# A change to a kernel

A Trainium2 kernel in raw Bass. Each change is traced through the code before it is run; then its result is given, and at the end why.

## The inputs

From the reference program:

~~~python
kernel_name = 'mk_xattn_ffn_d1_seqx_r8_2634f3'
~~~

The reference program's inputs, by name, type and shape:

~~~text
x: float32 [32, 56, 256]
ctx_2048: float32 [32, 1500, 256]
mask_BxS2_bf1: bool [32, 1500]
L0_xattn_Wq: float32 [256, 256]
L0_xattn_Wk: float32 [256, 64]
L0_xattn_Wv: float32 [256, 64]
L0_xattn_Wo: float32 [256, 256]
L0_ffn_gate_w: float32 [256, 32]
L0_ffn_wg: float32 [32, 256, 96]
L0_ffn_wu: float32 [32, 256, 96]
L0_ffn_wd: float32 [32, 96, 256]
L0_ffn_sg: float32 [256, 192]
L0_ffn_su: float32 [256, 192]
L0_ffn_sd: float32 [192, 256]
~~~

## The kernel

This version passes the check below. Parts that the changes do not touch are left out, as marked.

~~~python
from contextlib import ExitStack
import numpy as np
import concourse.bass as bass
from concourse import mybir
F32 = mybir.dt.float32
BF16 = mybir.dt.bfloat16
U8 = mybir.dt.uint8
F32R = mybir.dt.float32r
ALU = mybir.AluOpType
ACT = mybir.ActivationFunctionType
AX_X = mybir.AxisListType.X
B, NQ, D = 32, 56, 256
NK = 1500
G, J, DH = 4, 4, 16
H = G * J
T = B * NQ
NT = T // 128
BLK = 448
NBLK = T // BLK
E, TOPK, FE, FS = 32, 6, 96, 192
HID = E * FE + FS
NH = -(-HID // 128)
HP = NH * 128
EPS = 1e-5
THIRD = [(0, 512), (512, 512), (1024, NK - 1024)]
CHUNK = [(c, min(128, NK - c)) for c in range(0, NK, 128)]
NC = len(CHUNK)
QH = H * NQ
TQ = 2 * NQ
NU = 3 * 2 * G
def batch_order():
    cost = {"st": 36, "pv": 41, "kv": 86, "vt": 22, "last": 41, "mx": 15, "qb": 0, "o": 0}
    work = []
    for c in range(NC):
        if c == NC - 1:
            work.append(("mx",))
        work.append(("st", c))
        if c == 0:
            work += [("last",), ("o", 0), ("vt", 2)]
        if c in (2, 3, 4):
            work.append(("o", c - 1))
        if c == 5:
            work.append(("qb",))
        if c in KV_STEPS:
            work.append(("kv", KV_STEPS.index(c), 0))
        if c:
            work.append(("pv", c - 1))
        if c in KV_STEPS:
            work.append(("kv", KV_STEPS.index(c), 1))
        if c in (4, 8):
            work.append(("vt", c // 4 - 1))
    last = sum(cost[w[0]] for w in work) - UNITS_END
    order, done, n = [], 0, 0
    for w in work:
        order.append(w)
        done += cost[w[0]]
        burst = 0
        while n < NU and burst < UNITS_BURST and done >= UNITS_BEGIN + (last - UNITS_BEGIN) * n / (NU - 1):
            order.append(("u", n))
            n += 1
            burst += 1
    assert n == NU
    return order
UNITS_BEGIN, UNITS_END, UNITS_BURST = 80, 330, 2
KV_STEPS = (2, 6, 10)
ORDER = batch_order()
NBAND = 6
BANDS = NBAND * DH
EXTRA = BANDS
MASKROW = EXTRA + 12
ROWS = MASKROW + 1
MASKED = -2.0 ** 100
VSTEPS = [1, 2, 4]
UP = list(range(16, 32)) * 2
CREDIT = 2
def _dram_in(nc, name, shape, dt):
    return nc.dram_tensor(name, shape, dt, kind="ExternalInput").ap()
def build(nc, x_nat, x_tr, ctx_tr, mask, w_q, w_kv, w_o, gate_w, w_moe, c_ident, c_identb, c_krows,
          c_qrows, c_sel, out_tr):
    ctx = ExitStack()
    with ctx:
        def sb(name, shape, dt, scope=ctx):
            return scope.enter_context(nc.sbuf_tensor(name, shape, dt))
        def sem(name):
            return ctx.enter_context(nc.semaphore(name))
        ident = sb("ident", [128, 128], F32)
        identb = sb("identb", [128, 128], BF16)
        wq = sb("wq", [128, 2, D], F32)
        wkv = sb("wkv", [128, 2, 128], F32)
        wo = sb("wo", [128, J, D], F32)
        gate = sb("gate", [128, 2, E], F32)
        resid = sb("resid", [128, 2, T], F32)
# ... lines 93 to 100 left out
        att = ExitStack()
        qst = sb("qst", [ROWS, H, T], BF16, att)
        kvin = [sb(f"kvin{p}", [128, 2, NK], F32, att) for p in range(2)]
        kst = [sb(f"kst{p}", [ROWS, G, NK], BF16, att) for p in range(2)]
        kvf = [sb(f"kvf{p}", [128, 512], F32, att) for p in range(2)]
        kparts = [sb(f"kparts{p}", [64, 3, 512], BF16, att) for p in range(2)]
# ... lines 107 to 109 left out
        qs = [sb(f"qs{p}", [ROWS, QH], BF16, att) for p in range(2)]
        qb = [sb(f"qb{p}", [ROWS, QH], BF16, att) for p in range(2)]
        zero = sb("zero", [ROWS, 1], BF16, att)
# ... lines 113 to 115 left out
        nparts = sb("nparts", [TQ, 2 * G, 3], BF16, att)
        maskin = probs[0][:, :].bitcast(U8)[0:B, 0:NK]
        maskb = probs[1][:, :].bitcast(BF16)[0:B, 0:NK]
        qparts = sb("qparts", [128, 3, T], BF16, att)
        qf = [sb(f"qf{p}", [128, BLK], F32, att) for p in range(2)]
        qres = sb("qres", [128, BLK], F32, att)
        ssum, srec = (qf[p][:, 0:224] for p in range(2))
        attn_flat = attn[:, :, :].rearrange("p j t -> p (j t)")
        xnat = attn_flat[:, 0:NT * D].rearrange("p (n d) -> p n d", d=D)
        xnT = attn_flat[:, NT * D:NT * D + 2 * T].rearrange("p (h t) -> p h t", h=2)
        att.close()
        wmoe = sb("wmoe", [128, NH, 6, 128], F32)
        assert NH * 6 * 128 * 4 <= H * T * 2 + 2 * 2 * NK * 4
        x1nat, x2T = xnat, xnT
# ... lines 130 to 146 left out
        stp = [ctx.enter_context(nc.psum_tensor(f"stp{p}", [128, 2, 512], F32)) for p in range(2)]
        sbk = [ctx.enter_context(nc.psum_tensor(f"sbk{p}", [128, 512], F32)) for p in range(2)]
        obk = ctx.enter_context(nc.psum_tensor("obk", [128, 512], F32))
        misc = ctx.enter_context(nc.psum_tensor("misc", [128, 512], F32))
        sbkb = sbk[0][:, :].bitcast(BF16)
        qbank = [stp[0][:, 0, :], stp[0][:, 1, :], stp[1][:, 0, :], stp[1][:, 1, :]]
        k_parts = nc.dram_tensor("k_parts", (2, NBAND, DH * G, NK), BF16, kind="Internal").ap()
        q_parts = nc.dram_tensor("q_parts", (2, NBAND, 128, T), BF16, kind="Internal").ap()
        mask_bias = nc.dram_tensor("mask_bias", (B, NK), BF16, kind="Internal").ap()
        x_in = sem("x_in")
        small_in = sem("small_in")
        mask_in = sem("mask_in")
        rows_in = sem("rows_in")
        mask_cut = sem("mask_cut")
        mask_out = sem("mask_out")
# ... lines 162 to 165 left out
        xn_done = sem("xn_done")
        xt_ready = sem("xt_ready")
        xt_done = sem("xt_done")
        q_ready = sem("q_ready")
        q_out = sem("q_out")
        q_cut = sem("q_cut")
        qw_done = sem("qw_done")
        qst_in = sem("qst_in")
        kvin_in = [sem("kvin_in0"), sem("kvin_in1")]
        kv_ready = sem("kv_ready")
        kv_out = sem("kv_out")
        k_cut = sem("k_cut")
        kw_done = sem("kw_done")
        kst_in = [sem(f"kst_in{t}") for t in range(3)]
        vt_ready = sem("vt_ready")
        v_done = sem("v_done")
        s_ready = sem("s_ready")
# ... lines 183 to 185 left out
        qs_done = sem("qs_done")
        qb_done = sem("qb_done")
        qmax_done = sem("qmax_done")
        st_ready = sem("st_ready")
# ... lines 190 to 203 left out
        NWP = 4
        WP = [(n * NH // NWP, (n + 1) * NH // NWP) for n in range(NWP)]
# ... lines 206 to 214 left out
        out_done = sem("out_done")
        out_sent = sem("out_sent")
        block = ctx.enter_context(nc.Block())
        def over_batches(eng, part):
            part(-2, -1, 0, now=False, nxt=False, kv=True, end=False)
            part(-1, -1, 1, now=False, nxt=True, kv=True, end=False)
            part(0, 0, 0, now=True, nxt=True, kv=True, end=False)
            part(1, 0, 1, now=True, nxt=True, kv=True, end=True)
            with eng.Fori(1, B // 2 - 1) as i:
                for p in range(2):
                    part(2 * i + p, i, p, now=True, nxt=True, kv=True, end=True)
            part(B - 2, B // 2 - 1, 0, now=True, nxt=True, kv=False, end=True)
            part(B - 1, B // 2 - 1, 1, now=True, nxt=False, kv=False, end=True)
            part(B, B // 2, 0, now=False, nxt=False, kv=False, end=True)
        def included(now, nxt, kv, end):
            has = {"st": now, "pv": now, "u": nxt, "qb": nxt, "mx": nxt, "kv": kv, "last": end, "o": end}
            return [w for w in ORDER if (nxt if w == ("vt", 2) else kv if w[0] == "vt" else has[w[0]])]
        def wait_weights(eng, k):
            for n, (a, _) in enumerate(WP):
                if k == a:
                    eng.wait_ge(w_in[n], 16)
        @block.sync
        def _(sync):
            sync.dma_start(xnat, x_nat.rearrange("(n p) d -> p n d", p=128)).then_inc(x_in, 16)
            for dst, src in [(ident[:, :], c_ident), (identb[:, :], c_identb),
                             (wq[:, :, :], w_q.rearrange("(h p) n -> p h n", p=128)),
                             (wkv[:, :, :], w_kv.rearrange("(h p) n -> p h n", p=128)),
                             (wo[:, :, :], w_o), (gate[:, :, :], gate_w.rearrange("(h p) n -> p h n", p=128)),
                             (resid[:, :, :], x_tr.rearrange("(h p) t -> p h t", p=128))]:
                sync.dma_start(dst, src).then_inc(small_in, 16)
            for p in range(2):
                sync.dma_start(kvin[p][:, :, :], ctx_tr[p].rearrange("(h p) k -> p h k", p=128)) \
                    .then_inc(kvin_in[p], 16)
            sync.dma_start(maskin, mask).then_inc(mask_in, 16)
            for p in range(2):
                sync.dma_start(kst[p][EXTRA:MASKROW, :, :], c_krows).then_inc(rows_in, 16)
            sync.dma_start(qst[EXTRA:ROWS, :, :], c_qrows).then_inc(rows_in, 16)
            sync.wait_ge(mask_cut, 1)
            sync.dma_start(mask_bias, maskb).then_inc(mask_out, 16)
            sync.wait_ge(mask_out, 16)
            for m in range(2):
                sync.wait_ge(q_cut, 4 * NBLK * (m + 1))
                for band, part, n in [(0, 0, 3), (3, 1, 2), (5, 2, 1)]:
                    sync.dma_start(q_parts[m, band:band + n].rearrange("b r t -> r b t"),
                                   qparts[:, part:part + 1, :].to_broadcast([128, n, T])).then_inc(qw_done, 16)
                sync.wait_ge(qw_done, 48 * (m + 1))
                sync.dma_start(qst[0:BANDS, m * 8:m * 8 + 8, :],
                               q_parts[m].rearrange("b (d h) t -> (b d) h t", h=8)).then_inc(qst_in, 16)
            def part(b, i, p, now, nxt, kv, end):
                if nxt and kv:
                    sync.wait_ge(kv_ready, 3 * (b + 2))
                    load_ctx(b + 3, (p + 3) % 2)
                for t in range(3 if kv else 0):
                    k0, ks = THIRD[t]
                    k = 3 * (b + 2) + t
                    sync.wait_ge(k_cut, 3 * k + 3)
                    for band, m in [(0, 3), (3, 2), (5, 1)]:
                        if now and m == 1:
                            sync.wait_ge(st_ready, NC * b + 4 * t + 4)
                        sync.dma_start(k_parts[p, band:band + m, :, k0:k0 + ks].rearrange("b r k -> r b k"),
                                       kparts[(p + t) % 2][:, 0:m, 0:ks]).then_inc(kw_done, 16)
                    sync.wait_ge(kw_done, 48 * (k + 1))
                    sync.dma_start(kst[p][0:BANDS, :, k0:k0 + ks],
                                   k_parts[p, :, :, k0:k0 + ks].rearrange("b (d g) k -> (b d) g k", g=G)) \
                        .then_inc(kst_in[t], 16)
                    sync.dma_start(kst[p][MASKROW:ROWS, :, k0:k0 + ks],
                                   row(mask_bias, b + 2)[:, k0:k0 + ks].unsqueeze(1).to_broadcast([1, G, ks])) \
                        .then_inc(kst_in[t], 16)
            def row(a, r):
                return a[bass.ds(r, 1), :]
            def load_ctx(r, n):
                src = ctx_tr[bass.ds(r, 1)].rearrange("o (h p) k -> p (o h) k", p=128)
                sync.dma_start(kvin[n][:, :, :], src).then_inc(kvin_in[n], 16)
            over_batches(sync, part)
            sync.wait_ge(qs_done, B)
            sync.wait_ge(kv_ready, 3 * B)
            sync.wait_ge(kvin_in[0], 16 * (B // 2 + 1))
# ... lines 292 to 302 left out
        def _(pe):
            def turn(src, n, banks, ready, before, base):
                pe.wait_ge(before, base + 2 * n + 2)
                if n >= 2:
                    pe.wait_ge(xt_done, base // 2 + n - 1)
                for a in range(2):
                    for h in range(2):
                        mm = pe.transpose(banks[n % 2][:, h * 256 + a * 128:h * 256 + a * 128 + 128],
                                          src[:, 2 * n + a, h * 128:h * 128 + 128], ident[:, :])
                mm.then_inc(ready, 1)
            pe.wait_ge(small_in, 16 * 7)
            for n in range(NT // 2):
                turn(xnat, n, sbk, xt_ready, xn_done, 0)
            pe.wait_ge(xt_done, NT // 2)
            for m in range(2):
                for t in range(NBLK):
                    if m:
                        pe.wait_ge(q_out, NBLK * (m - 1) + t + 1)
                    for h in range(2):
                        mm = pe.matmul(qbank[t][:, 0:BLK], wq[:, h, m * 128:m * 128 + 128],
                                       xnT[:, h, bass.ds(t * BLK, BLK)], start=(h == 0), stop=(h == 1))
                    mm.then_inc(q_ready, 1)
            def scores(b, p, c):
                k0, ks = CHUNK[c]
                if c == 0:
                    pe.wait_ge(qmax_done, b + 1)
                pe.wait_ge(exp_done, NC * b + c - 1 + CREDIT)
                for g in range(G):
                    mm = pe.matmul(stp[c % 2][0:ks, g // 2, (g % 2) * 224:(g % 2) * 224 + 224],
                                   kst[p][:, g, k0:k0 + ks], qb[p][:, g * 224:g * 224 + 224], start=True, stop=True)
                mm.then_inc(st_ready, 1)
            def values(b, p, c):
                ks = CHUNK[c][1]
                if c == 0:
                    pe.wait_ge(o_done, b + 1)
                if c % 4 == 0:
                    pe.wait_ge(v_done, 4 * b + VSTEPS[c // 4])
                pe.wait_ge(exp_done, NC * b + c + 1 + CREDIT)
                for g in range(G):
                    mm = pe.matmul(obk[32 * g:32 * g + 32, 0:224], vaug[p][0:ks, c, g, :],
                                   probs[c % 2][0:ks, g * 224:g * 224 + 224], start=(c == 0), stop=(c == NC - 1))
                if c == NC - 1:
                    mm.then_inc(pv_ready, 1)
            def unit(b, n, u):
                t, q = divmod(u, 2 * G)
                k0, ks = THIRD[t]
                if q == 0:
                    pe.wait_ge(kst_in[t], 32 * (b + 1))
                if u == 0:
                    pe.wait_ge(qs_done, b + 1)
                if u >= 2 or not isinstance(b, int) or b > 0:
                    pe.wait_ge(max_done, NU * b + u - 1)
                pe.matmul(sbk[u % 2][0:TQ, 0:ks], qs[n][:, q * TQ:q * TQ + TQ],
                          kst[n][:, q // 2, k0:k0 + ks], start=True, stop=True).then_inc(s_ready, 1)
            def project(b, i, p, t, h):
                k0, ks = THIRD[t]
                if h == 0:
                    if not isinstance(b, int) or b or t:
                        pe.wait_ge(v_done, 4 * b + (VSTEPS[t - 1] if t else 0))
                    if t == 0:
                        pe.wait_ge(kvin_in[p], 16 * (i + 1))
                mm = pe.matmul(misc[:, 0:ks], wkv[:, h, :], kvin[p][:, h, k0:k0 + ks], start=(h == 0), stop=(h == 1))
                if h == 1:
                    mm.then_inc(kv_ready, 1)
            def turn_v(b, p, t):
                pe.wait_ge(kv_out, 2 * (3 * b + t) + 2)
                for a in range(4):
                    ks = CHUNK[4 * t + a][1]
                    mm = pe.transpose(misc[0:ks, a * 128:a * 128 + 128],
                                      kvf[(p + t) % 2][:, a * 128:a * 128 + ks], ident[:, :])
                mm.then_inc(vt_ready, 1)
            def turn_max(b):
                pe.wait_ge(nmax_step, 5 * (b + 1))
                for q in range(2 * G):
                    mm = pe.transpose(sbkb[EXTRA:EXTRA + 3, q * TQ:q * TQ + TQ], nparts[:, q, :],
                                      identb[0:TQ, 0:TQ])
                mm.then_inc(nmaxT_ready, 1)
            def part(b, i, p, now, nxt, kv, end):
                for w in included(now, nxt, kv, end):
                    if w[0] == "st":
                        scores(b, p, w[1])
                    elif w[0] == "pv":
                        values(b, p, w[1])
                    elif w[0] == "u":
                        unit(b + 1, (p + 1) % 2, w[1])
                    elif w[0] == "kv":
                        project(b + 2, i + 1, p, w[1], w[2])
                    elif w[0] == "vt" and w[1] == 2:
                        turn_v(b + 1, (p + 1) % 2, 2)
                    elif w[0] == "vt":
                        turn_v(b + 2, p, w[1])
                    elif w[0] == "mx":
                        turn_max(b + 1)
                    elif w[0] == "last":
                        values(b - 1, (p + 1) % 2, NC - 1)
            pe.wait_ge(q_out, 2 * NBLK)
            pe.wait_ge(rows_in, 48)
            over_batches(pe, part)
            for t in range(NBLK):
# ... lines 402 to 437 left out
            PARTS = [(0, 0), (0, 1), (1, 0)]
# ... lines 439 to 470 left out
        def _(act):
            act.wait_ge(ones_set, 1)
            for n in range(CREDIT):
                nc.scalar.activation(warm[:, n:n + 1], warm[:, n:n + 1], ACT.Exp).then_inc(exp_done, 1)
            act.wait_ge(var_done, 1)
            nc.scalar.activation(std[:, :], var[:, :], ACT.Sqrt).then_inc(std_done, 1)
            for n in range(NT // 2):
                act.wait_ge(xt_ready, n + 1)
                nc.scalar.copy(xnT[:, :, n * 256:n * 256 + 256],
                               sbk[n % 2][:, :].rearrange("p (h t) -> p h t", h=2)).then_inc(xt_done, 1)
            for k in range(2 * NBLK):
                act.wait_ge(q_ready, k + 1)
                if k >= 2:
                    act.wait_ge(q_cut, 4 * (k - 1))
                nc.scalar.mul(qf[k % 2][:, :], qbank[k % NBLK][:, 0:BLK], DH ** -0.5).then_inc(q_out, 1)
            def take_v(b, p, t):
                act.wait_ge(vt_ready, 3 * b + t + 1)
                for a, z, ks in ([(0, 4, 128)] if t < 2 else [(0, 3, 128), (3, 4, CHUNK[-1][1])]):
                    nc.scalar.copy(vaug[p][0:ks, 4 * t + a:4 * t + z, :, 0:DH],
                                          misc[0:ks, :].rearrange("k (c w g d) -> k c w g d", w=2, g=G, d=DH)
                                          [:, a:z, 1]).then_inc(v_done, 1)
            def part(b, i, p, now, nxt, kv, end):
                for w in included(now, nxt, kv, end):
                    if w[0] == "st":
                        c = w[1]
                        ks = CHUNK[c][1]
                        act.wait_ge(st_ready, NC * b + c + 1)
                        nc.scalar.activation(probs[c % 2][0:ks, :].rearrange("k (a n) -> k a n", a=2),
                                             stp[c % 2][0:ks, :, 0:448], ACT.Exp).then_inc(exp_done, 1)
                    elif w[0] == "vt" and w[1] == 2:
                        take_v(b + 1, (p + 1) % 2, 2)
                    elif w[0] == "vt":
                        take_v(b + 2, p, w[1])
                    elif w[0] == "kv" and w[2] == 1:
                        t = w[1]
                        k = 3 * (b + 2) + t
                        n = (p + t) % 2
                        ts = THIRD[t][1]
                        act.wait_ge(kv_ready, k + 1)
                        if not isinstance(k, int) or k >= 2:
                            act.wait_ge(vt_ready, k - 1)
                            act.wait_ge(k_cut, 3 * (k - 1))
                            act.wait_ge(kw_done, 48 * (k - 1))
                        nc.scalar.copy(kparts[n][:, 0, 0:ts], misc[0:64, 0:ts]).then_inc(kv_out, 1)
                        nc.scalar.copy(kvf[n][:, 0:ts], misc[:, 0:ts]).then_inc(kv_out, 1)
            act.wait_ge(ones_set, 4)
            over_batches(act, part)
            for n in range(NT // 2):
                act.wait_ge(x1t_ready, n + 1)
                nc.scalar.copy(x1nat[:, 2 * n:2 * n + 2, :],
                               sbk[n % 2][:, :].rearrange("p (a d) -> p a d", a=2)).then_inc(x1_done, 1)
            act.wait_ge(var_done, 2)
            nc.scalar.activation(std[:, :], var[:, :], ACT.Sqrt).then_inc(std_done, 1)
            for n in range(NT // 2):
                act.wait_ge(xt_ready, NT // 2 + n + 1)
                nc.scalar.copy(x2p[0][:, :, n * 256:n * 256 + 256],
                               sbk[n % 2][:, :].rearrange("p (h t) -> p h t", h=2)).then_inc(x2_high, 1)
                nc.scalar.copy(x2T[:, :, n * 256:n * 256 + 256],
                               sbk[n % 2][:, :].rearrange("p (h t) -> p h t", h=2)).then_inc(xt_done, 1)
# ... lines 530 to 532 left out
            def cut_gu(k):
                nc.scalar.copy(wgup[k % 2][0][:, :, :], wmoe[:, k, 0:4, :]).then_inc(gu_cut[0], 1)
            def cut_d(k):
                nc.scalar.copy(wdp[k % 2][0][:, :, :], wmoe[:, k, 4:6, :]).then_inc(d_cut[0], 1)
# ... lines 537 to 549 left out
            with act.Fori(1, NBLK) as t:
                tiles(t, False)
            act.wait_ge(down_done, NH * NBLK - 2)
            cut_d(NH - 1)
        @block.gpsimd
        def _(pool):
            nc.gpsimd.memset(warm[:, :], 0.0).then_inc(ones_set, 1)
            nc.gpsimd.memset(zero[:, :], 0.0).then_inc(ones_set, 1)
            for n in range(2):
                nc.gpsimd.memset(vaug[n][:, :, :, DH:32], 1.0).then_inc(ones_set, 1)
            def part(b, i, p, now, nxt, kv, end):
                for t in range(3 if kv else 0):
                    k = 3 * (b + 2) + t
                    n = (p + t) % 2
                    ts = THIRD[t][1]
                    pool.wait_ge(kv_out, 2 * k + 2)
                    if not (isinstance(k, int) and k == 0):
                        pool.wait_ge(k_cut, 3 * k)
                    nc.gpsimd.tensor_tensor(kres[:, 0:ts], kvf[n][0:64, 0:ts], kparts[n][:, 0, 0:ts],
                                            ALU.subtract).then_inc(k_cut, 1)
                    nc.gpsimd.tensor_tensor(kparts[n][:, 1, 0:ts], kvf[n][0:64, 0:ts], kparts[n][:, 0, 0:ts],
                                            ALU.subtract).then_inc(k_cut, 1)
                    pool.wait_ge(k_cut, 3 * k + 2)
                    nc.gpsimd.tensor_tensor(kparts[n][:, 2, 0:ts], kres[:, 0:ts], kparts[n][:, 1, 0:ts],
                                            ALU.subtract).then_inc(k_cut, 1)
                    if t != 1:
                        continue
                    if now:
                        pool.wait_ge(st_ready, NC * b + 1)
                        pool.wait_ge(qb_done, b + 1)
                    pool.wait_ge(ones_set, 4)
                    pool.wait_ge(rows_in, 48)
                    pool.wait_ge(qst_in, 32)
                    q = qst[:, :, bass.ds((b + 2) * NQ, NQ)]
                    nc.gpsimd.tensor_tensor(qs[p][:, :].rearrange("r (h q) -> r h q", h=H), q,
                                            zero[:, :].unsqueeze(2).to_broadcast([ROWS, H, NQ]), ALU.add) \
                        .then_inc(qs_done, 1)
            over_batches(pool, part)
            for n in range(NT // 2):
                pool.wait_ge(xt_done, NT // 2 + n + 1)
                c = slice(n * 256, n * 256 + 256)
                nc.gpsimd.tensor_tensor(x2p[1][:, :, c], x2T[:, :, c], x2p[0][:, :, c], ALU.subtract) \
                    .then_inc(x2_cut, 1)
            def cut_gu(s, k):
                pool.wait_ge(gu_cut[0], s + 1)
                nc.gpsimd.tensor_tensor(wgup[k % 2][1][:, :, :], wmoe[:, k, 0:4, :], wgup[k % 2][0][:, :, :],
                                        ALU.subtract).then_inc(gu_cut[1], 1)
            def cut_d(s, k):
                pool.wait_ge(d_cut[0], s + 1)
                nc.gpsimd.tensor_tensor(wdp[k % 2][1][:, :, :], wmoe[:, k, 4:6, :], wdp[k % 2][0][:, :, :],
                                        ALU.subtract).then_inc(d_cut[1], 1)
# ... lines 601 to 616 left out
        def _(dve):
            step = [0]
            def own(ins):
                ins.then_inc(vec, 1)
                step[0] += 1
                return step[0]
# ... lines 623 to 625 left out
            def layer_norm(x, turn):
                for n in range(NT):
                    last = own(nc.vector.bn_stats(stats[:, n, :], x[:, n, :]))
                dve.wait_ge(vec, last)
                for n in range(NT):
                    last = own(nc.vector.bn_aggr(mv[:, n, :], stats[:, n, :]))
                dve.wait_ge(vec, last)
                nc.vector.tensor_scalar(var[:, :], mv[:, :, 1], EPS, None, ALU.add).then_inc(var_done, 1)
                dve.wait_ge(std_done, turn)
                dve.wait_ge(vec, own(nc.vector.reciprocal(rstd[:, :], std[:, :])))
                dve.wait_ge(vec, own(nc.vector.tensor_tensor(newt[:, :], rstd[:, :], rstd[:, :], ALU.mult)))
                dve.wait_ge(vec, own(nc.vector.tensor_tensor(newt[:, :], newt[:, :], var[:, :], ALU.mult)))
                dve.wait_ge(vec, own(nc.vector.tensor_scalar(newt[:, :], newt[:, :], -0.5, 1.5, ALU.mult, ALU.add)))
                dve.wait_ge(vec, own(nc.vector.tensor_tensor(rstd[:, :], rstd[:, :], newt[:, :], ALU.mult)))
                for n in range(NT):
                    nc.vector.tensor_scalar(x[:, n, :], x[:, n, :], mv[:, n, 0:1], rstd[:, n:n + 1],
                                            ALU.subtract, ALU.mult).then_inc(xn_done, 1)
            dve.wait_ge(x_in, 16)
            layer_norm(xnat, 1)
            for k in range(2 * NBLK):
                m, t = divmod(k, NBLK)
                c = slice(t * BLK, t * BLK + BLK)
                dve.wait_ge(q_out, k + 1)
                if m and t == 0:
                    dve.wait_ge(qw_done, 48)
                nc.vector.tensor_copy(qparts[:, 0, c], qf[k % 2][:, :]).then_inc(q_cut, 1)
                dve.wait_ge(q_cut, 4 * k + 1)
                nc.vector.tensor_tensor(qres[:, :], qf[k % 2][:, :], qparts[:, 0, c], ALU.subtract).then_inc(q_cut, 1)
                dve.wait_ge(q_cut, 4 * k + 2)
                nc.vector.tensor_copy(qparts[:, 1, c], qres[:, :]).then_inc(q_cut, 1)
                dve.wait_ge(q_cut, 4 * k + 3)
                nc.vector.tensor_tensor(qparts[:, 2, c], qres[:, :], qparts[:, 1, c], ALU.subtract).then_inc(q_cut, 1)
                dve.wait_ge(q_cut, 4 * k + 4)
            nc.vector.memset(nmax[:, :], 0.0).then_inc(o_done, 1)
            dve.wait_ge(o_done, 1)
            def minus_max(b, p):
                dve.wait_ge(max_done, NU * (b + 1))
                nc.vector.tensor_reduce(nmax[:, :], maxp[:, :, :], AX_X, ALU.max, negate=True) \
                    .then_inc(nmax_step, 1)
                dve.wait_ge(nmax_step, 5 * b + 1)
                nc.vector.tensor_copy(nparts[:, :, 0], nmax[:, :]).then_inc(nmax_step, 1)
                dve.wait_ge(nmax_step, 5 * b + 2)
                nc.vector.tensor_tensor(nres[:, :], nmax[:, :], nparts[:, :, 0], ALU.subtract) \
                    .then_inc(nmax_step, 1)
                dve.wait_ge(nmax_step, 5 * b + 3)
                nc.vector.tensor_copy(nparts[:, :, 1], nres[:, :]).then_inc(nmax_step, 1)
                dve.wait_ge(nmax_step, 5 * b + 4)
                nc.vector.tensor_tensor(nparts[:, :, 2], nres[:, :], nparts[:, :, 1], ALU.subtract) \
                    .then_inc(nmax_step, 1)
                dve.wait_ge(nmaxT_ready, b + 1)
                dve.wait_ge(qb_done, b + 1)
                nc.vector.tensor_copy(qb[p][EXTRA:EXTRA + 3, :], sbkb[EXTRA:EXTRA + 3, 0:QH]) \
                    .then_inc(qmax_done, 1)
            def finish(b, n):
                if n == 0:
                    dve.wait_ge(pv_ready, b + 1)
                    nc.vector.tensor_copy(attn[:, :, bass.ds(b * NQ, NQ)],
                                          obk[:, 0:224].rearrange("p (j q) -> p j q", j=J)).then_inc(norm_step, 1)
                    nc.vector.stream_shuffle(ssum, obk[:, 0:224], UP).then_inc(o_done, 1)
                elif n < 3:
                    if n == 1:
                        dve.wait_ge(o_done, b + 2)
                    c = slice((n - 1) * 112, n * 112)
                    nc.vector.reciprocal(srec[:, c], ssum[:, c]).then_inc(norm_step, 1)
                else:
                    o = attn[:, :, bass.ds(b * NQ, NQ)]
                    dve.wait_ge(norm_step, 4 * b + 3)
                    nc.vector.tensor_tensor(o, o, srec.rearrange("p (j q) -> p j q", j=J), ALU.mult) \
                        .then_inc(norm_step, 1)
            def part(b, i, p, now, nxt, kv, end):
                bn = b + 1
                for w in included(now, nxt, kv, end):
                    if w[0] == "u":
                        t, q = divmod(w[1], 2 * G)
                        dve.wait_ge(s_ready, NU * bn + w[1] + 1)
                        nc.vector.tensor_reduce(maxp[:, q, t:t + 1], sbk[w[1] % 2][0:TQ, 0:THIRD[t][1]], AX_X,
                                                ALU.max).then_inc(max_done, 1)
                    elif w[0] == "qb":
                        dve.wait_ge(qs_done, bn + 1)
                        if now:
                            dve.wait_ge(st_ready, NC * b + 1)
                        nc.vector.tensor_copy(qb[(p + 1) % 2][:, :], qs[(p + 1) % 2][:, :]).then_inc(qb_done, 1)
                    elif w[0] == "mx":
                        minus_max(bn, (p + 1) % 2)
                    elif w[0] == "o":
                        finish(b - 1, w[1])
            over_batches(dve, part)
            for t in range(NBLK):
                dve.wait_ge(y_ready, t + 1)
                r = resid[:, :, bass.ds(t * BLK, BLK)]
                nc.vector.tensor_tensor(r, r, stp[t % 2][:, :, 0:BLK], ALU.add).then_inc(res_done, 1)
            dve.wait_ge(x1_done, NT // 2)
            layer_norm(x1nat, 2)
# ... lines 719 to 808 left out
def kernel(x, ctx_2048, mask_BxS2_bf1, L0_xattn_Wq, L0_xattn_Wk, L0_xattn_Wv, L0_xattn_Wo, L0_ffn_gate_w,
# ... lines 810 to 812 left out
    def f(a):
        return np.asarray(a)
    def wide(routed, shared):
        a = np.concatenate([f(routed).transpose(1, 0, 2).reshape(D, E * FE), f(shared)], 1)
        return np.pad(a, ((0, 0), (0, HP - HID)))
    x2 = f(x).reshape(T, D)
    wq = f(L0_xattn_Wq).reshape(D, 2, 8, DH).transpose(0, 1, 3, 2).reshape(D, D)
    wk = f(L0_xattn_Wk).reshape(D, G, DH).transpose(0, 2, 1).reshape(D, G * DH)
    wo = np.pad(f(L0_xattn_Wo).reshape(G, J, DH, D).transpose(0, 2, 1, 3), ((0, 0), (0, DH), (0, 0), (0, 0)))
# ... lines 822 to 839 left out
    out = nc.dram_tensor("out_tr", (D, T), F32, kind="ExternalOutput").ap()
# ... lines 841 to 844 left out
~~~

## The check

Each version is built for the chip and then run in the instruction-level simulator with its race detector on. The run must end, and the outputs must be finite and agree with the reference within bounds. A version can fail by a data race, a semaphore race, a deadlock, NaN or inf, wrong values, a read of memory that it has not written, or a refusal by the build. The simulator fills memory that was never written with NaN and refuses most reads of bytes that still belong to an earlier tile.

## Change 1, to the kernel above

~~~diff
--- before.py
+++ after.py
@@ -64,7 +64,8 @@
 UNITS_BEGIN, UNITS_END, UNITS_BURST = 80, 330, 2
 KV_STEPS = (2, 6, 10)
 ORDER = batch_order()
-NBAND = 6
+QBANDS = [0, 0, 0, 1, 1, 2]
+NBAND = len(QBANDS)
 BANDS = NBAND * DH
 EXTRA = BANDS
 MASKROW = EXTRA + 12
@@ -116,13 +117,15 @@
         nparts = sb("nparts", [TQ, 2 * G, 3], BF16, att)
         maskin = probs[0][:, :].bitcast(U8)[0:B, 0:NK]
         maskb = probs[1][:, :].bitcast(BF16)[0:B, 0:NK]
-        qparts = sb("qparts", [128, 3, T], BF16, att)
         qf = [sb(f"qf{p}", [128, BLK], F32, att) for p in range(2)]
         qres = sb("qres", [128, BLK], F32, att)
         ssum, srec = (qf[p][:, 0:224] for p in range(2))
         attn_flat = attn[:, :, :].rearrange("p j t -> p (j t)")
         xnat = attn_flat[:, 0:NT * D].rearrange("p (n d) -> p n d", d=D)
         xnT = attn_flat[:, NT * D:NT * D + 2 * T].rearrange("p (h t) -> p h t", h=2)
+        qparts0 = sb("qparts0", [128, 3, T], BF16, att)
+        qparts = [qparts0[:, :, :],
+                  attn_flat[:, 0:3 * T // 2].bitcast(BF16).rearrange("p (n t) -> p n t", n=3)]
         att.close()
         wmoe = sb("wmoe", [128, NH, 6, 128], F32)
         assert NH * 6 * 128 * 4 <= H * T * 2 + 2 * 2 * NK * 4
@@ -150,11 +153,14 @@
         misc = ctx.enter_context(nc.psum_tensor("misc", [128, 512], F32))
         sbkb = sbk[0][:, :].bitcast(BF16)
         qbank = [stp[0][:, 0, :], stp[0][:, 1, :], stp[1][:, 0, :], stp[1][:, 1, :]]
-        k_parts = nc.dram_tensor("k_parts", (2, NBAND, DH * G, NK), BF16, kind="Internal").ap()
-        q_parts = nc.dram_tensor("q_parts", (2, NBAND, 128, T), BF16, kind="Internal").ap()
+        k_parts = nc.dram_tensor("k_parts", (2, 3, DH * G, NK), BF16, kind="Internal").ap()
+        q_parts = nc.dram_tensor("q_parts", (2, 128, 3, T), BF16, kind="Internal").ap()
         mask_bias = nc.dram_tensor("mask_bias", (B, NK), BF16, kind="Internal").ap()
         x_in = sem("x_in")
+        wkv_in = sem("wkv_in")
+        wq_in = sem("wq_in")
         small_in = sem("small_in")
+        resid_in = sem("resid_in")
         mask_in = sem("mask_in")
         rows_in = sem("rows_in")
         mask_cut = sem("mask_cut")
@@ -215,68 +221,65 @@
         out_done = sem("out_done")
         out_sent = sem("out_sent")
         block = ctx.enter_context(nc.Block())
+        def first_batch(part):
+            part(-2, -1, 0, kv=True)
         def over_batches(eng, part):
-            part(-2, -1, 0, now=False, nxt=False, kv=True, end=False)
-            part(-1, -1, 1, now=False, nxt=True, kv=True, end=False)
-            part(0, 0, 0, now=True, nxt=True, kv=True, end=False)
-            part(1, 0, 1, now=True, nxt=True, kv=True, end=True)
+            part(-1, -1, 1, kv=True, turn=True)
+            part(-1, -1, 1, nxt=True)
+            part(0, 0, 0, now=True, nxt=True, turn=True, kv=True)
+            part(1, 0, 1, now=True, nxt=True, turn=True, kv=True, end=True)
             with eng.Fori(1, B // 2 - 1) as i:
                 for p in range(2):
-                    part(2 * i + p, i, p, now=True, nxt=True, kv=True, end=True)
-            part(B - 2, B // 2 - 1, 0, now=True, nxt=True, kv=False, end=True)
-            part(B - 1, B // 2 - 1, 1, now=True, nxt=False, kv=False, end=True)
-            part(B, B // 2, 0, now=False, nxt=False, kv=False, end=True)
-        def included(now, nxt, kv, end):
+                    part(2 * i + p, i, p, now=True, nxt=True, turn=True, kv=True, end=True)
+            part(B - 2, B // 2 - 1, 0, now=True, nxt=True, turn=True, end=True)
+            part(B - 1, B // 2 - 1, 1, now=True, end=True)
+            part(B, B // 2, 0, end=True)
+        def included(now, nxt, turn, kv, end):
             has = {"st": now, "pv": now, "u": nxt, "qb": nxt, "mx": nxt, "kv": kv, "last": end, "o": end}
-            return [w for w in ORDER if (nxt if w == ("vt", 2) else kv if w[0] == "vt" else has[w[0]])]
+            return [w for w in ORDER if (turn if w == ("vt", 2) else kv if w[0] == "vt" else has[w[0]])]
         def wait_weights(eng, k):
             for n, (a, _) in enumerate(WP):
                 if k == a:
                     eng.wait_ge(w_in[n], 16)
         @block.sync
         def _(sync):
-            sync.dma_start(xnat, x_nat.rearrange("(n p) d -> p n d", p=128)).then_inc(x_in, 16)
-            for dst, src in [(ident[:, :], c_ident), (identb[:, :], c_identb),
-                             (wq[:, :, :], w_q.rearrange("(h p) n -> p h n", p=128)),
-                             (wkv[:, :, :], w_kv.rearrange("(h p) n -> p h n", p=128)),
-                             (wo[:, :, :], w_o), (gate[:, :, :], gate_w.rearrange("(h p) n -> p h n", p=128)),
-                             (resid[:, :, :], x_tr.rearrange("(h p) t -> p h t", p=128))]:
-                sync.dma_start(dst, src).then_inc(small_in, 16)
-            for p in range(2):
+            def load_kvin(p):
                 sync.dma_start(kvin[p][:, :, :], ctx_tr[p].rearrange("(h p) k -> p h k", p=128)) \
                     .then_inc(kvin_in[p], 16)
             sync.dma_start(maskin, mask).then_inc(mask_in, 16)
+            sync.dma_start(xnat, x_nat.rearrange("(n p) d -> p n d", p=128)).then_inc(x_in, 16)
+            sync.dma_start(ident[:, :], c_ident).then_inc(wkv_in, 16)
+            sync.dma_start(wkv[:, :, :], w_kv.rearrange("(h p) n -> p h n", p=128)).then_inc(wkv_in, 16)
+            load_kvin(0)
+            sync.dma_start(wq[:, :, :], w_q.rearrange("(h p) n -> p h n", p=128)).then_inc(wq_in, 16)
             for p in range(2):
                 sync.dma_start(kst[p][EXTRA:MASKROW, :, :], c_krows).then_inc(rows_in, 16)
+            load_kvin(1)
             sync.dma_start(qst[EXTRA:ROWS, :, :], c_qrows).then_inc(rows_in, 16)
+            for dst, src in [(identb[:, :], c_identb), (wo[:, :, :], w_o),
+                             (gate[:, :, :], gate_w.rearrange("(h p) n -> p h n", p=128))]:
+                sync.dma_start(dst, src).then_inc(small_in, 16)
             sync.wait_ge(mask_cut, 1)
             sync.dma_start(mask_bias, maskb).then_inc(mask_out, 16)
             sync.wait_ge(mask_out, 16)
-            for m in range(2):
-                sync.wait_ge(q_cut, 4 * NBLK * (m + 1))
-                for band, part, n in [(0, 0, 3), (3, 1, 2), (5, 2, 1)]:
-                    sync.dma_start(q_parts[m, band:band + n].rearrange("b r t -> r b t"),
-                                   qparts[:, part:part + 1, :].to_broadcast([128, n, T])).then_inc(qw_done, 16)
-                sync.wait_ge(qw_done, 48 * (m + 1))
-                sync.dma_start(qst[0:BANDS, m * 8:m * 8 + 8, :],
-                               q_parts[m].rearrange("b (d h) t -> (b d) h t", h=8)).then_inc(qst_in, 16)
-            def part(b, i, p, now, nxt, kv, end):
-                if nxt and kv:
+            def part(b, i, p, now=False, nxt=False, turn=False, kv=False, end=False):
+                if turn and kv:
                     sync.wait_ge(kv_ready, 3 * (b + 2))
                     load_ctx(b + 3, (p + 3) % 2)
                 for t in range(3 if kv else 0):
                     k0, ks = THIRD[t]
                     k = 3 * (b + 2) + t
                     sync.wait_ge(k_cut, 3 * k + 3)
+                    for a, z in [(0, 1), (1, 3)]:
+                        if now and a == 1:
+                            sync.wait_ge(st_ready, NC * b + 4 * t + 4)
+                        sync.dma_start(k_parts[p, a:z, :, k0:k0 + ks].rearrange("n r k -> r n k"),
+                                       kparts[(p + t) % 2][:, a:z, 0:ks]).then_inc(kw_done, 16)
+                    sync.wait_ge(kw_done, 32 * (k + 1))
                     for band, m in [(0, 3), (3, 2), (5, 1)]:
-                        if now and m == 1:
-                            sync.wait_ge(st_ready, NC * b + 4 * t + 4)
-                        sync.dma_start(k_parts[p, band:band + m, :, k0:k0 + ks].rearrange("b r k -> r b k"),
-                                       kparts[(p + t) % 2][:, 0:m, 0:ks]).then_inc(kw_done, 16)
-                    sync.wait_ge(kw_done, 48 * (k + 1))
-                    sync.dma_start(kst[p][0:BANDS, :, k0:k0 + ks],
-                                   k_parts[p, :, :, k0:k0 + ks].rearrange("b (d g) k -> (b d) g k", g=G)) \
-                        .then_inc(kst_in[t], 16)
+                        sync.dma_start(kst[p][band * DH:(band + m) * DH, :, k0:k0 + ks],
+                                       k_parts[p, 0:m, :, k0:k0 + ks].rearrange("n (d g) k -> (n d) g k", g=G)) \
+                            .then_inc(kst_in[t], 16)
                     sync.dma_start(kst[p][MASKROW:ROWS, :, k0:k0 + ks],
                                    row(mask_bias, b + 2)[:, k0:k0 + ks].unsqueeze(1).to_broadcast([1, G, ks])) \
                         .then_inc(kst_in[t], 16)
@@ -285,6 +288,15 @@
             def load_ctx(r, n):
                 src = ctx_tr[bass.ds(r, 1)].rearrange("o (h p) k -> p (o h) k", p=128)
                 sync.dma_start(kvin[n][:, :, :], src).then_inc(kvin_in[n], 16)
+            first_batch(part)
+            for m in range(2):
+                sync.wait_ge(q_cut, 3 * NBLK * (m + 1))
+                sync.dma_start(q_parts[m], qparts[m]).then_inc(qw_done, 16)
+                sync.wait_ge(qw_done, 16 * (m + 1))
+                for band, n in enumerate(QBANDS):
+                    sync.dma_start(qst[band * DH:band * DH + DH, m * 8:m * 8 + 8, :],
+                                   q_parts[m, :, n].rearrange("(d h) t -> d h t", h=8)).then_inc(qst_in, 16)
+            sync.dma_start(resid[:, :, :], x_tr.rearrange("(h p) t -> p h t", p=128)).then_inc(resid_in, 16)
             over_batches(sync, part)
             sync.wait_ge(qs_done, B)
             sync.wait_ge(kv_ready, 3 * B)
@@ -310,18 +322,6 @@
                         mm = pe.transpose(banks[n % 2][:, h * 256 + a * 128:h * 256 + a * 128 + 128],
                                           src[:, 2 * n + a, h * 128:h * 128 + 128], ident[:, :])
                 mm.then_inc(ready, 1)
-            pe.wait_ge(small_in, 16 * 7)
-            for n in range(NT // 2):
-                turn(xnat, n, sbk, xt_ready, xn_done, 0)
-            pe.wait_ge(xt_done, NT // 2)
-            for m in range(2):
-                for t in range(NBLK):
-                    if m:
-                        pe.wait_ge(q_out, NBLK * (m - 1) + t + 1)
-                    for h in range(2):
-                        mm = pe.matmul(qbank[t][:, 0:BLK], wq[:, h, m * 128:m * 128 + 128],
-                                       xnT[:, h, bass.ds(t * BLK, BLK)], start=(h == 0), stop=(h == 1))
-                    mm.then_inc(q_ready, 1)
             def scores(b, p, c):
                 k0, ks = CHUNK[c]
                 if c == 0:
@@ -347,7 +347,7 @@
                 t, q = divmod(u, 2 * G)
                 k0, ks = THIRD[t]
                 if q == 0:
-                    pe.wait_ge(kst_in[t], 32 * (b + 1))
+                    pe.wait_ge(kst_in[t], 64 * (b + 1))
                 if u == 0:
                     pe.wait_ge(qs_done, b + 1)
                 if u >= 2 or not isinstance(b, int) or b > 0:
@@ -377,8 +377,8 @@
                     mm = pe.transpose(sbkb[EXTRA:EXTRA + 3, q * TQ:q * TQ + TQ], nparts[:, q, :],
                                       identb[0:TQ, 0:TQ])
                 mm.then_inc(nmaxT_ready, 1)
-            def part(b, i, p, now, nxt, kv, end):
-                for w in included(now, nxt, kv, end):
+            def part(b, i, p, now=False, nxt=False, turn=False, kv=False, end=False):
+                for w in included(now, nxt, turn, kv, end):
                     if w[0] == "st":
                         scores(b, p, w[1])
                     elif w[0] == "pv":
@@ -395,7 +395,22 @@
                         turn_max(b + 1)
                     elif w[0] == "last":
                         values(b - 1, (p + 1) % 2, NC - 1)
-            pe.wait_ge(q_out, 2 * NBLK)
+            pe.wait_ge(wkv_in, 32)
+            first_batch(part)
+            for n in range(NT // 2):
+                turn(xnat, n, sbk, xt_ready, xn_done, 0)
+            pe.wait_ge(xt_done, NT // 2)
+            pe.wait_ge(wq_in, 16)
+            for m in range(2):
+                for t in range(NBLK):
+                    if m:
+                        pe.wait_ge(q_out, 2 * (NBLK * (m - 1) + t + 1))
+                    for h in range(2):
+                        mm = pe.matmul(qbank[t][:, 0:BLK], wq[:, h, m * 128:m * 128 + 128],
+                                       xnT[:, h, bass.ds(t * BLK, BLK)], start=(h == 0), stop=(h == 1))
+                    mm.then_inc(q_ready, 1)
+            pe.wait_ge(q_out, 4 * NBLK)
+            pe.wait_ge(small_in, 48)
             pe.wait_ge(rows_in, 48)
             over_batches(pe, part)
             for t in range(NBLK):
@@ -474,23 +489,14 @@
                 nc.scalar.activation(warm[:, n:n + 1], warm[:, n:n + 1], ACT.Exp).then_inc(exp_done, 1)
             act.wait_ge(var_done, 1)
             nc.scalar.activation(std[:, :], var[:, :], ACT.Sqrt).then_inc(std_done, 1)
-            for n in range(NT // 2):
-                act.wait_ge(xt_ready, n + 1)
-                nc.scalar.copy(xnT[:, :, n * 256:n * 256 + 256],
-                               sbk[n % 2][:, :].rearrange("p (h t) -> p h t", h=2)).then_inc(xt_done, 1)
-            for k in range(2 * NBLK):
-                act.wait_ge(q_ready, k + 1)
-                if k >= 2:
-                    act.wait_ge(q_cut, 4 * (k - 1))
-                nc.scalar.mul(qf[k % 2][:, :], qbank[k % NBLK][:, 0:BLK], DH ** -0.5).then_inc(q_out, 1)
             def take_v(b, p, t):
                 act.wait_ge(vt_ready, 3 * b + t + 1)
                 for a, z, ks in ([(0, 4, 128)] if t < 2 else [(0, 3, 128), (3, 4, CHUNK[-1][1])]):
                     nc.scalar.copy(vaug[p][0:ks, 4 * t + a:4 * t + z, :, 0:DH],
                                           misc[0:ks, :].rearrange("k (c w g d) -> k c w g d", w=2, g=G, d=DH)
                                           [:, a:z, 1]).then_inc(v_done, 1)
-            def part(b, i, p, now, nxt, kv, end):
-                for w in included(now, nxt, kv, end):
+            def part(b, i, p, now=False, nxt=False, turn=False, kv=False, end=False):
+                for w in included(now, nxt, turn, kv, end):
                     if w[0] == "st":
                         c = w[1]
                         ks = CHUNK[c][1]
@@ -510,10 +516,23 @@
                         if not isinstance(k, int) or k >= 2:
                             act.wait_ge(vt_ready, k - 1)
                             act.wait_ge(k_cut, 3 * (k - 1))
-                            act.wait_ge(kw_done, 48 * (k - 1))
+                            act.wait_ge(kw_done, 32 * (k - 1))
                         nc.scalar.copy(kparts[n][:, 0, 0:ts], misc[0:64, 0:ts]).then_inc(kv_out, 1)
                         nc.scalar.copy(kvf[n][:, 0:ts], misc[:, 0:ts]).then_inc(kv_out, 1)
             act.wait_ge(ones_set, 4)
+            first_batch(part)
+            for n in range(NT // 2):
+                act.wait_ge(xt_ready, n + 1)
+                nc.scalar.copy(xnT[:, :, n * 256:n * 256 + 256],
+                               sbk[n % 2][:, :].rearrange("p (h t) -> p h t", h=2)).then_inc(xt_done, 1)
+            for k in range(2 * NBLK):
+                m, t = divmod(k, NBLK)
+                act.wait_ge(q_ready, k + 1)
+                nc.scalar.mul(qparts[m][:, 0, t * BLK:t * BLK + BLK], qbank[t][:, 0:BLK], DH ** -0.5) \
+                    .then_inc(q_out, 1)
+                if k >= 2:
+                    act.wait_ge(q_cut, 3 * (k - 1))
+                nc.scalar.mul(qf[k % 2][:, :], qbank[t][:, 0:BLK], DH ** -0.5).then_inc(q_out, 1)
             over_batches(act, part)
             for n in range(NT // 2):
                 act.wait_ge(x1t_ready, n + 1)
@@ -557,7 +576,11 @@
             nc.gpsimd.memset(zero[:, :], 0.0).then_inc(ones_set, 1)
             for n in range(2):
                 nc.gpsimd.memset(vaug[n][:, :, :, DH:32], 1.0).then_inc(ones_set, 1)
-            def part(b, i, p, now, nxt, kv, end):
+            def take_q(b, p):
+                nc.gpsimd.tensor_tensor(qs[p][:, :].rearrange("r (h q) -> r h q", h=H), qst[:, :, bass.ds(b * NQ, NQ)],
+                                        zero[:, :].unsqueeze(2).to_broadcast([ROWS, H, NQ]), ALU.add) \
+                    .then_inc(qs_done, 1)
+            def part(b, i, p, now=False, nxt=False, turn=False, kv=False, end=False):
                 for t in range(3 if kv else 0):
                     k = 3 * (b + 2) + t
                     n = (p + t) % 2
@@ -572,18 +595,17 @@
                     pool.wait_ge(k_cut, 3 * k + 2)
                     nc.gpsimd.tensor_tensor(kparts[n][:, 2, 0:ts], kres[:, 0:ts], kparts[n][:, 1, 0:ts],
                                             ALU.subtract).then_inc(k_cut, 1)
-                    if t != 1:
-                        continue
-                    if now:
+                    if now and t == 1:
                         pool.wait_ge(st_ready, NC * b + 1)
                         pool.wait_ge(qb_done, b + 1)
+                        take_q(b + 2, p)
+                if nxt and not now:
                     pool.wait_ge(ones_set, 4)
                     pool.wait_ge(rows_in, 48)
-                    pool.wait_ge(qst_in, 32)
-                    q = qst[:, :, bass.ds((b + 2) * NQ, NQ)]
-                    nc.gpsimd.tensor_tensor(qs[p][:, :].rearrange("r (h q) -> r h q", h=H), q,
-                                            zero[:, :].unsqueeze(2).to_broadcast([ROWS, H, NQ]), ALU.add) \
-                        .then_inc(qs_done, 1)
+                    pool.wait_ge(qst_in, 16 * 2 * NBAND)
+                    take_q(0, 0)
+                    take_q(1, 1)
+            first_batch(part)
             over_batches(pool, part)
             for n in range(NT // 2):
                 pool.wait_ge(xt_done, NT // 2 + n + 1)
@@ -644,18 +666,14 @@
             layer_norm(xnat, 1)
             for k in range(2 * NBLK):
                 m, t = divmod(k, NBLK)
-                c = slice(t * BLK, t * BLK + BLK)
-                dve.wait_ge(q_out, k + 1)
-                if m and t == 0:
-                    dve.wait_ge(qw_done, 48)
-                nc.vector.tensor_copy(qparts[:, 0, c], qf[k % 2][:, :]).then_inc(q_cut, 1)
-                dve.wait_ge(q_cut, 4 * k + 1)
-                nc.vector.tensor_tensor(qres[:, :], qf[k % 2][:, :], qparts[:, 0, c], ALU.subtract).then_inc(q_cut, 1)
-                dve.wait_ge(q_cut, 4 * k + 2)
-                nc.vector.tensor_copy(qparts[:, 1, c], qres[:, :]).then_inc(q_cut, 1)
-                dve.wait_ge(q_cut, 4 * k + 3)
-                nc.vector.tensor_tensor(qparts[:, 2, c], qres[:, :], qparts[:, 1, c], ALU.subtract).then_inc(q_cut, 1)
-                dve.wait_ge(q_cut, 4 * k + 4)
+                q = qparts[m][:, :, t * BLK:t * BLK + BLK]
+                dve.wait_ge(q_out, 2 * (k + 1))
+                nc.vector.tensor_tensor(qres[:, :], qf[k % 2][:, :], q[:, 0], ALU.subtract).then_inc(q_cut, 1)
+                dve.wait_ge(q_cut, 3 * k + 1)
+                nc.vector.tensor_copy(q[:, 1], qres[:, :]).then_inc(q_cut, 1)
+                dve.wait_ge(q_cut, 3 * k + 2)
+                nc.vector.tensor_tensor(q[:, 2], qres[:, :], q[:, 1], ALU.subtract).then_inc(q_cut, 1)
+                dve.wait_ge(q_cut, 3 * k + 3)
             nc.vector.memset(nmax[:, :], 0.0).then_inc(o_done, 1)
             dve.wait_ge(o_done, 1)
             def minus_max(b, p):
@@ -692,9 +710,9 @@
                     dve.wait_ge(norm_step, 4 * b + 3)
                     nc.vector.tensor_tensor(o, o, srec.rearrange("p (j q) -> p j q", j=J), ALU.mult) \
                         .then_inc(norm_step, 1)
-            def part(b, i, p, now, nxt, kv, end):
+            def part(b, i, p, now=False, nxt=False, turn=False, kv=False, end=False):
                 bn = b + 1
-                for w in included(now, nxt, kv, end):
+                for w in included(now, nxt, turn, kv, end):
                     if w[0] == "u":
                         t, q = divmod(w[1], 2 * G)
                         dve.wait_ge(s_ready, NU * bn + w[1] + 1)
@@ -710,6 +728,7 @@
                     elif w[0] == "o":
                         finish(b - 1, w[1])
             over_batches(dve, part)
+            dve.wait_ge(resid_in, 16)
             for t in range(NBLK):
                 dve.wait_ge(y_ready, t + 1)
                 r = resid[:, :, bass.ds(t * BLK, BLK)]
~~~

### Trace

1. Hunks in order.
   - `QBANDS`, NBAND still 6.
   - `qparts` becomes a list: `qparts0` (same 3*T bf16) and a view of `attn_flat[:, 0:3*T//2]`, which overlays `xnat` and perhaps `xnT`.
   - `k_parts` is (2,3,64,NK); `q_parts` is (2,128,3,T). New semaphores `wkv_in`, `wq_in`, `resid_in`.
   - `first_batch` is split off; `part(-1)` runs twice (kv+turn, then nxt).
   - Sync: load order, k writes as 2 DMAs (32 per k), 3+1 reads into `kst` (64 per batch), q reads per band, late `resid` load.
   - PE: projection of batch 0 before the q phase. ACT: direct bf16 write of part 0. Pool: `take_q`. DVE: three `q_cut` per k, `resid_in` wait.

2. The attn overlay. T = 32*56 = 1792 and NT = 14, so NT*D = 3584 and `xnat` is fp32 columns 0..3583. `xnT` is 3584..7167. The view takes 3*1792/2 = 2688 fp32 columns, inside `xnat` only. Is `xnat` still read when qparts[1] is written? The first write is ACT at k=4, `qparts[m][:, 0, ...]` after `q_ready` 5. PE reaches that matmul after all seven `turn` calls and `pe.wait_ge(xt_done, NT // 2)`. The transposes that read `xnat` therefore completed before ACT copied them, and DVE's normalising writes precede them through `xn_done`. Closed.

3. Does attention's own write to `attn` overrun qparts[1] while DMA still reads it? The read is `sync.dma_start(q_parts[m], qparts[m])` and sync waits `qw_done` 32 before the qst reads. `finish(0, 0)` writes `attn` after `pv_ready`, which needs scores, `qs_done`, and Pool's `qst_in` wait of 16*2*6 = 192. Sync issues 6 DMAs per m, 12*16 = 192, so that wait covers both. Closed.

4. ACT q loop. For k, PSUM bank `qbank[t]` is read twice, `q_out` +2 each k. PE for m=1, t waits `2*(t+1)`: both reads of k=t are done. `qf[k%2]` is rewritten at k≥2 after `q_cut` ≥ 3(k-1): DVE's work of k-2 is complete. DVE waits `2*(k+1)`: ACT's count is in order on one engine, and k+1's increments come later, so the value implies both writes of k. DVE's subtraction reads `q[:, 0]` (bf16) and `qf`: `qres` overwrite at k+1 follows `q_cut` 3k+3. Closed. The first half, qparts[0], has separate storage, so the dropped `qw_done` wait is not needed.

5. Does `first_batch` run on every engine with matching counts? PE, ACT, Pool and sync call it; DVE has no part there, and included(kv only) gives "kv" and vt 0/1, none of which DVE handles. PE, b=-2, i=-1: `project(0, 0, 0, t, h)`, with `wkv_in` 32 covering ident and wkv, and `kvin_in[0]` 16. `turn_v(0,0,0/1)` waits `kv_out` 2 and 4. ORDER has kv steps at c=2, 6, 10 and vt at 4, 8. project t=1 waits `v_done` VSTEPS[0]=1; t=2 waits 2. ACT's `take_v` supplies these after `ones_set` 4. Is there a circular wait at ACT's start?

6. ACT waits `var_done` 1 before `first_batch`; DVE produces that after `x_in`, with no dependence on PE. The second `act.wait_ge(ones_set, 4)` precedes `first_batch`. DVE next waits `std_done`, then normalises. ACT first_batch kv t=2 is k=2: waits `vt_ready` 1, `k_cut` 3, `kw_done` 32. Sync must reach first_batch: it first waits `mask_cut` 1. The mask cutter's lines are left out (lines 601 to 616 or 623 to 625); it must not depend on anything later. Any cutter placed before DVE's layer_norm needs only `mask_in`, now issued first. `maskb` on probs[1] is untouched.

7. `kw_done` threshold: sync issues two DMAs per k and waits 32(k+1) before the next k; ACT waits 32(k-1), meaning k-2 complete. Since sync waits for the full total before issuing more, the count cannot be met by a different mix. Closed. Pool's `kparts` reads complete by `k_cut`.

8. `k_parts` reuse: buffer p is rewritten for batch b+2 while batch b's kst reads may be pending. Those reads incremented `kst_in[t]`, which PE's units waited on at 64(b+1): 3 band DMAs + 1 mask DMA = 64. With now, sync's write of [1:3] waits `st_ready` NC*b+4t+4, implying batch b's units passed. But the a=0 write to `k_parts[p, 0:1]` occurs before that wait. What orders it after batch b's reads? `k_cut` 3k+3 depends on Pool, ACT, PE's project(b+2) in part b. PE's part b comes after units of batch b in part b-1, which waited `kst_in[t]` 64(b+1) for all t. Ordered. For batch 1 the units are in part 0 and project(3) in part 1: fine. Batch 0: units of 0 in the second part(-1), project(2) in part 0: fine.

9. `kst[p]` overwrite for batch b+2 while scores of batch b read: the wait at a=1 precedes all `kst` DMAs. `st_ready` NC*b+4t+4 covers chunks to 4t+3: 512-column third t. For t=2, 12 chunks: NC = 12. Units on `kst[p]` finished earlier on PE. Read shape: `k_parts[p, 0:m]` as "(n d) g k" with r=(d g): (m*16, 4, ks) matches the `kst` rows; bands [0,1,2],[0,1],[0] equal k bands as formerly. Old k parts: 0:m for bands (0,3),(3,2),(5,1): same. q bands 0,0,0,1,1,2 match the former.

10. Shape legality: "n (d g) k -> (n d) g k" merges n stride 64*NK with d stride 4*NK: 16*4*NK = 64*NK, mergeable on `k_parts` since its dims 1 and 2 are adjacent. `q_parts[m, :, n]` is [128, T] with row step 3T; "(d h) t" gives d step 24T, fine; destination [16, 8, T].

11. `kst_in` mix: four DMAs per (t, batch). Could batch b+1's increments fill 64(b+1)? Batch b+1's kst DMAs for t come after `kw_done` waits that do not wait for batch b's kst DMAs. For batch 0 and 1: the threshold 64 on `kst_in[0]` for unit(0) could be met by part(-1)'s increments mixed with batch 0's. Formerly the same overlap existed with part(-2), part(-1), where units of batch 0 ran in part(-1) interleaved with its kv work. Ordering test now: first_batch issues batch 0's third 0; then part(-1) issues batch 1's third 0 after `k_cut` 12.

12. Correction to step 11: is a wait between them present? PE's first part(-1) call (kv, turn) runs project(1,...) without waiting `kst_in`, so nothing on PE gates batch 1's `kst_in[0]` DMAs on batch 0's. In the earlier version the batch 0 units were interleaved with that same part. `unit(0,0,0)` enters ORDER once `done` ≥ 80 (36+41+22 = 99 after chunk 0), ahead of `("kv",0,0)` at c=2, so its wait on `kst_in[0]` came first. Unit 8 falls near 80+8*48.3 = 466, before kv step 1 at c=6; unit 16 near 853, before kv step 2. The split into `part(-1, ..., kv=True, turn=True)` and then `part(-1, ..., nxt=True)` removes that gate for batches 0 and 1 alone.

13. Can another wait stand in for it? Sync, between the two batches, waits `q_cut`, `qw_done`, `kv_ready`, `k_cut` and `kw_done`; none counts a `kst` DMA. ACT and Pool never wait on `kst_in`. So `pe.wait_ge(kst_in[t], 64 * (b + 1))` with b=0 can be met by, for instance, 48 from batch 0 plus 16 from batch 1. The Trainium skill's DMA page says completion is not FIFO per issuing engine and warns that DMAs in flight sharing a semaphore can pass a wait early. The batch 0 copies have a long q phase in which to land, so values would likely be right, yet no wait on `kst_in` stands between their increments and batch 1's. In the steady loop, units of b+1 still precede project(b+2, t): that part holds.

14. Remaining places. `take_q(0,0)`, `take_q(1,1)` plus one per part 0..29 give 32 `qs_done`, matching sync's wait for B. `turn_v(0,0,2)` runs in the first part(-1) before project(1), which waits `v_done` 4; `take_v` supplies 1+1+2. Batch 1's t=0 uses kparts[1], last used by k=1: ACT's waits at k=3 (`k_cut` 6, `kw_done` 64) cover it. `resid` is first seen read after `dve.wait_ge(resid_in, 16)`; unit(0) to unit(1) otherwise keeps its `max_done` chain. PE waits `small_in` 48 before identb is used; wo and gate are covered too. Lines of the left-out regions cannot be tested.

15. Forecast: no deadlock, layout or value fault appears. The one open place is `kst_in[t]` at its first threshold of 64, where increments for batches 0 and 1 are not separated by any wait on `kst_in`. A race detector that follows DMA completions should report that semaphore at the first units of batch 0, before any output exists.

Verdict before the run: it fails with a semaphore race (chance of passing: 30 in 100).

### Result

The version failed with a semaphore race.

~~~text
SemaphoreRace: SP (I-117) increments semaphore 127:kst_in0 from 64 to 80 and is not ordered after PE (I-511)'s wait for it >= 64, which can be met by SP (I-75) (incremented it to 64) and also by this update: on hardware the wait may pass after either.
~~~

## Trying a fix

Steps 12 and 13 found this fault: semaphore 127:kst_in0 reaching 64 is batch 0's fourth copy (I-75), SP I-117 adds batch 1's first, and PE I-511 is `unit`'s wait with b=0. SP must see 64 on all three `kst_in` before batch 1.

~~~diff
--- before.py
+++ after.py
@@ -298,4 +298,6 @@
                                    q_parts[m, :, n].rearrange("(d h) t -> d h t", h=8)).then_inc(qst_in, 16)
             sync.dma_start(resid[:, :, :], x_tr.rearrange("(h p) t -> p h t", p=128)).then_inc(resid_in, 16)
+            for t in range(3):
+                sync.wait_ge(kst_in[t], 64)
             over_batches(sync, part)
             sync.wait_ge(qs_done, B)
~~~

Batch 1's increments now follow, in SP program order, the four that each threshold of 64 counts, so none can stand in for a batch 0 copy. Later batches keep PE's `unit` waits ahead of `project`. The new waits need only DMAs already issued in `first_batch`, so no cycle arises, and no count or space changes. The remaining risk is a fault in left-out lines, or one hidden behind this message. Chance of passing: 84 in 100.

The patched version passed the check.

The pass confirms that the SP waits remove the reported semaphore race and expose no other fault in the simulator; the patched version was not run on a chip. The patch cures the fault. SP's `load_ctx(2, 0)` and all of batch 1's copies wait for every third of batch 0. The cause's "SP must see 64" is too strong: a PE wait before each `project(1, t)` would also order them.

## Why change 1 failed

The deciding rule is that an increment which a wait did not count is safe when it is ordered after the wait, or after the increments that the wait counted. Before the change one `part(-1, ...)` held both steps, with unit 0 before `("kv", 0, 0)` in ORDER, so PE's wait came first. After the split PE runs `project(1, t)` before its first `kst_in` wait, and SP did not wait for batch 0's copies, so batch 1's increments are ordered after neither. The Trainium skill's DMA page warns that two DMAs in flight sharing a semaphore can pass a wait early. So this wait alone does not keep PE from stale `kst`; whether a chip would read it, with the q phase between, was not run.

The trace in hindsight. Steps 12 and 13 decided it: the order numbers recount (99 before unit 0, spacing 48.3, unit 8 at 466, unit 16 at 853), and batch 1's copies are ungated. Step 11's "Formerly the same overlap existed" is false, as step 12 finds. Step 8 has one false reason for the failing version: "Batch 0: units of 0 in the second part(-1), project(2) in part 0: fine" rests on the 64 wait, which does not prove batch 0's copies done there; the 128 wait of batch 1's units, ahead of project(2, t) in part 0, does. In the patched version SP's own waits prove it too. Step 6 on the mask cutter rests on left-out lines, and step 13's "values would likely be right" is a guess. The patched version's pass settles in the simulator the doubt on the mask cutter.

To carry over. When a setup pass is split so that loads for two buffers are issued before the consumer's first wait, check whether both count on one DMA semaphore and whether a wait still separates their increments.
